# Last three output tiles moved to their own PSUM banks, with early loads of their gate and residual rows

A Trainium2 kernel in raw Bass, reviewed for correctness before it was run.

## The reference

~~~python
import numpy as np
import jax
import jax.numpy as jnp
def _softmax(x, axis=-1):
    return jax.nn.softmax(x, axis=axis)
def _gelu(x):
    return jax.nn.gelu(x, approximate=True)
def _silu(x):
    return jax.nn.silu(x)
def _sigmoid(x):
    return jax.nn.sigmoid(x)
def _layernorm(x, axis=-1, eps=1e-05):
    m = jnp.mean(x, axis=axis, keepdims=True)
    v = jnp.var(x, axis=axis, keepdims=True)
    return (x - m) / jnp.sqrt(v + eps)
def _scatter_add(tgt, idx, src, axis=0):
    return tgt.at[idx].add(src)
def _segment_sum(src, seg, n):
    return jax.ops.segment_sum(src, seg, n)
kernel_name = 'mk_recurrent_d1_jaxref_r8_9edaf7'
def setup_inputs(seed: int=0):
    np.random.seed(seed)
    _w = jnp.asarray
    def _L0_attn_setup():
        import jax, jax.numpy as jnp
        import numpy as np
        import math
        B, S, D = (1, 256, 512)
        H, KV, HD = (32, 8, 128)
        GROUPS = H // KV
        SYS_LEN, IMG_LEN = (35, 72)
        ENH, SUP = (1.5, 0.5)
        ROPE_BASE = 10000.0
        def _rope_cos_sin(seq_len, dtype):
            inv_freq = 1.0 / ROPE_BASE ** (jnp.arange(0, HD, 2, dtype=jnp.float32) / HD)
            pos = jnp.arange(seq_len, dtype=jnp.float32)
            freqs = pos[:, None] * inv_freq[None, :]
            emb = jnp.concatenate([freqs, freqs], axis=-1)
            return (jnp.cos(emb).astype(dtype), jnp.sin(emb).astype(dtype))
        def _rotate_half(x):
            x1, x2 = (x[..., :HD // 2], x[..., HD // 2:])
            return jnp.concatenate([-x2, x1], axis=-1)
        key = jax.random.key(seed)
        ks = jax.random.split(key, 5)
        scale = 0.02
        return {'hidden_states': jax.random.normal(ks[0], (B, S, D), dtype=jnp.float32), 'wq': jax.random.normal(ks[1], (H * HD, D), dtype=jnp.float32) * scale, 'wk': jax.random.normal(ks[2], (KV * HD, D), dtype=jnp.float32) * scale, 'wv': jax.random.normal(ks[3], (KV * HD, D), dtype=jnp.float32) * scale, 'wo': jax.random.normal(ks[4], (D, H * HD), dtype=jnp.float32) * scale}
    _L0_attn_in = _L0_attn_setup()
    def _L0_ffn_setup():
        import jax, jax.numpy as jnp
        import numpy as np
        LORA_SCALE = 16.0 / jnp.sqrt(16.0)
        TOP_K = 2
        key = jax.random.key(seed)
        k1, k2, k3, k4 = jax.random.split(key, 4)
        B_, S, D, O, E, R = (4, 256, 512, 512, 4, 16)
        x = jax.random.normal(k1, (B_, S, D), dtype=jnp.float32)
        router_w = jax.random.normal(k2, (E, D), dtype=jnp.float32) * 0.02
        A = jax.random.normal(k3, (E, R, D), dtype=jnp.float32) * 0.02
        B = jax.random.normal(k4, (O,), dtype=jnp.float32)
        B = jax.random.normal(k4, (E, O, R), dtype=jnp.float32) * 0.02
        return {'x': x, 'router_w': router_w, 'A': A, 'B': B}
    _L0_ffn_in = _L0_ffn_setup()
    _d = {'L0_attn_hidden_states': _L0_attn_in['hidden_states'], 'L0_attn_wq': _L0_attn_in['wq'], 'L0_attn_wk': _L0_attn_in['wk'], 'L0_attn_wv': _L0_attn_in['wv'], 'L0_attn_wo': _L0_attn_in['wo'], 'L0_ffn_router_w': _L0_ffn_in['router_w'], 'L0_ffn_A': _L0_ffn_in['A'], 'L0_ffn_B': _L0_ffn_in['B']}
    _x0 = _d['L0_attn_hidden_states']
    _d['L0_attn_hidden_states'] = jax.random.normal(jax.random.fold_in(jax.random.key(seed), 1), (8, 256, 512), dtype=_x0.dtype)
    del _x0
    return _d
def reference(L0_attn_hidden_states, L0_attn_wq, L0_attn_wk, L0_attn_wv, L0_attn_wo, L0_ffn_router_w, L0_ffn_A, L0_ffn_B):
    def _L0_attn_ref(hidden_states, wq, wk, wv, wo):
        import jax, jax.numpy as jnp
        import numpy as np
        import math
        B, S, D = (1, 256, 512)
        H, KV, HD = (32, 8, 128)
        GROUPS = H // KV
        SYS_LEN, IMG_LEN = (35, 72)
        ENH, SUP = (1.5, 0.5)
        ROPE_BASE = 10000.0
        def _rope_cos_sin(seq_len, dtype):
            inv_freq = 1.0 / ROPE_BASE ** (jnp.arange(0, HD, 2, dtype=jnp.float32) / HD)
            pos = jnp.arange(seq_len, dtype=jnp.float32)
            freqs = pos[:, None] * inv_freq[None, :]
            emb = jnp.concatenate([freqs, freqs], axis=-1)
            return (jnp.cos(emb).astype(dtype), jnp.sin(emb).astype(dtype))
        def _rotate_half(x):
            x1, x2 = (x[..., :HD // 2], x[..., HD // 2:])
            return jnp.concatenate([-x2, x1], axis=-1)
        bsz, q_len, _ = hidden_states.shape
        dt = hidden_states.dtype
        q = (hidden_states @ wq.T).reshape(bsz, q_len, H, HD).transpose(0, 2, 1, 3)
        k = (hidden_states @ wk.T).reshape(bsz, q_len, KV, HD).transpose(0, 2, 1, 3)
        v = (hidden_states @ wv.T).reshape(bsz, q_len, KV, HD).transpose(0, 2, 1, 3)
        cos, sin = _rope_cos_sin(q_len, dt)
        q = q * cos + _rotate_half(q) * sin
        k = k * cos + _rotate_half(k) * sin
        k = jnp.repeat(k, GROUPS, axis=1)
        v = jnp.repeat(v, GROUPS, axis=1)
        scores = jnp.einsum('bhqd,bhkd->bhqk', q, k) / math.sqrt(HD)
        kpos = jnp.arange(q_len)
        key_scale = jnp.where(kpos < SYS_LEN, SUP, jnp.where(kpos < SYS_LEN + IMG_LEN, ENH, 1.0)).astype(dt)
        qpos = jnp.arange(q_len)
        row_sel = (qpos >= SYS_LEN + IMG_LEN)[:, None]
        scale = jnp.where(row_sel, key_scale[None, :], jnp.ones((), dt))
        scores = scores * scale
        causal = jnp.where(qpos[:, None] >= kpos[None, :], 0.0, jnp.finfo(jnp.float32).min)
        scores = scores + causal.astype(dt)
        probs = jax.nn.softmax(scores.astype(jnp.float32), axis=-1).astype(dt)
        attn = jnp.einsum('bhqk,bhkd->bhqd', probs, v)
        attn = attn.transpose(0, 2, 1, 3).reshape(bsz, q_len, H * HD)
        return attn @ wo.T
    def _L0_ffn_ref(x, router_w, A, B):
        import jax, jax.numpy as jnp
        import numpy as np
        LORA_SCALE = 16.0 / jnp.sqrt(16.0)
        TOP_K = 2
        D = x.shape[-1]
        flat = x.reshape(-1, D)
        logits = flat @ router_w.T
        topk_vals, topk_idx = jax.lax.top_k(logits, TOP_K)
        sparse = jnp.full_like(logits, -jnp.inf)
        rows = jnp.arange(logits.shape[0])[:, None]
        sparse = sparse.at[rows, topk_idx].set(topk_vals)
        gates = jax.nn.softmax(sparse, axis=-1)
        mid = jnp.einsum('tf,erf->ter', flat, A)
        all_deltas = jnp.einsum('ter,eor->teo', mid, B) * LORA_SCALE
        delta = jnp.einsum('te,teo->to', gates, all_deltas)
        return delta.reshape(*x.shape[:-1], -1)
    x = L0_attn_hidden_states
    xn = _layernorm(x, axis=-1)
    s = _L0_attn_ref(xn, L0_attn_wq, L0_attn_wk, L0_attn_wv, L0_attn_wo)
    g = _silu(_L0_ffn_ref(xn, L0_ffn_router_w, L0_ffn_A, L0_ffn_B))
    x = x + s * g
    return x
_drawn_inputs = setup_inputs
def setup_inputs(seed=0):
    import zlib
    import numpy as np
    out = dict(_drawn_inputs(seed))
    spreads = {}
    factors = {'L0_attn_wq': 8.0,
     'L0_attn_wk': 8.0,
     'L0_attn_wv': 8.0,
     'L0_attn_wo': 8.0,
     'L0_ffn_router_w': 8.0,
     'L0_ffn_A': 8.0,
     'L0_ffn_B': 8.0}
    for name, (base, spread) in spreads.items():
        noise = np.random.default_rng([zlib.crc32(name.encode()), seed]).standard_normal(out[name].shape)
        drawn = base * np.exp(spread * noise) if base else spread * noise
        out[name] = jnp.asarray(drawn.astype(out[name].dtype))
    for name, factor in factors.items():
        out[name] = (out[name] * factor).astype(out[name].dtype)
    return out
~~~

## The kernel before

This version passed the check below.

Parts that the change does not touch are left out, as marked.

~~~python
from contextlib import ExitStack
import numpy as np
import concourse.bass as bass
from concourse import mybir
F32 = mybir.dt.float32
F32R = mybir.dt.float32r
ALU = mybir.AluOpType
ACT = mybir.ActivationFunctionType
AX = mybir.AxisListType
P = 128
BATCHES, SEQ, DM = 8, 256, 512
HEADS, KV_HEADS, HD = 32, 8, 128
GROUP = HEADS // KV_HEADS
EXPERTS, RANK = 4, 16
LORA_SCALE = 16.0 / 16.0 ** 0.5
SYS_LEN, IMG_LEN, ENHANCE, SUPPRESS = 35, 72, 1.5, 0.5
ROPE_BASE = 10000.0
EPS = 1e-5
TOKENS = BATCHES * SEQ
TILES = TOKENS // P
BLOCK = 2 * SEQ
BLOCKS = TOKENS // BLOCK
BLOCK_TILES = BLOCK // P
UNITS = KV_HEADS * BLOCKS
ITEMS = 4 * UNITS
DC = DM // P
ROWS = P + SEQ
MASKED = 3.0e38
WK, WQ, WV, WO = 0, 1, 5, 6
CHUNKS = 10
AR = EXPERTS * RANK + EXPERTS
T_COSQ, T_SINQ, T_COSK, T_SINK, T_MASK, T_RATIO, T_IDENT = 0, 256, 512, 768, 1024, 1280, 1408
T_COLS = 1536
K, H0, H1, H2, H3 = range(5)
KINDS = ["k", "h0", "h1", "h2", "h3"]
BUF = {K: 0, H0: 1, H1: 0, H2: 1, H3: 1}
V, VT0, VT1 = 5, 6, 7
def build(nc, x, w_seq, a_r, b_t, tables, out):
    g_dram = nc.dram_tensor("gate_scratch", (TILES, P, DM), F32).ap()
# ... lines 40 to 42 left out
    with ctx:
        def sb(name, shape, dt=F32, scope=ctx):
            return scope.enter_context(nc.sbuf_tensor(name, shape, dt))
        def pb(name, shape):
            return ctx.enter_context(nc.psum_tensor(name, shape, F32))
        def sem(name):
            return ctx.enter_context(nc.semaphore(name))
# ... lines 50 to 55 left out
        AR_END = TILES * DM - ffn_bytes // 4 + DC * AR
# ... lines 57 to 151 left out
        ratio_done = sem("ratio_done")
        masked_done = sem("masked_done")
        exp_done = sem("exp_done")
        inv_done = sem("inv_done")
        probs_ready = sem("probs_ready")
        pT_ps = sem("pT_ps")
        pThi_done = sem("pThi_done")
        pT_ready = sem("pT_ready")
        pv_done = sem("pv_done")
        attnhi_done = sem("attnhi_done")
        attn_ready = sem("attn_ready")
        o_done = sem("o_done")
        y_added = sem("y_added")
        y_cleared = sem("y_cleared")
        xg_in = sem("xg_in")
        y_gated = sem("y_gated")
        y_final = sem("y_final")
        out_done = sem("out_done")
        X_FIRST = 2 * BLOCK_TILES
        steps = [("x", t) for t in range(X_FIRST, TILES)]
        for b in range(BLOCKS):
            steps += [("ar", b), ("mt", b)]
        steps += [("route", 0), ("route", 1)]
        for b in range(BLOCKS):
            steps += [("gt", b)] + [("d", BLOCK_TILES * b + t) for t in range(BLOCK_TILES)]
        places = [(0, 1, 3)] + [(0, j, p) for j in (2, 3) for p in (0, 1, 3)]
        places += [(1, j, p) for j in range(4) for p in ((0, 1, 3), (0, 3), (1, 3), (0, 1, 3))[j]]
        places += [(2, 0, 2), (2, 0, 3), (2, 1, 0), (2, 1, 2), (2, 1, 3), (2, 2, 1), (2, 2, 3)]
        places += [(2, 3, p) for p in range(4)] + [(3, 0, p) for p in range(4)]
        places += [(3, 1, 0), (3, 1, 3), (3, 2, 1), (3, 2, 3), (3, 3, 0), (3, 3, 1)]
        side_plan, through_ps = {}, 0
        for place, (what, i) in zip(places, steps):
            side_plan[place] = (what, i, through_ps)
            through_ps += what != "route"
        assert len(places) >= len(steps)
        SIDE_X = TILES - X_FIRST
        def side_uses(u, j, p):
            return sum(1 for at, (what, _, _) in side_plan.items() if at < (u, j, p) and what != "route")
        def wait_side(eng, uses):
            if uses > SIDE_X:
                eng.wait_ge(side_out, uses - SIDE_X)
            elif uses:
                eng.wait_ge(xlo_done, X_FIRST + uses)
        silu_at = {i: before + 1 - SIDE_X for what, i, before in side_plan.values() if what == "d"}
        def side_at(u, j, p):
            return side_plan.get((u, j, p)) if isinstance(u, int) else None
        block = ctx.enter_context(nc.Block())
        FINAL = UNITS - BLOCKS
        LAST = UNITS - 1
        def slots(eng, u):
            return {c: (4 * u + c if isinstance(u, int) else eng.snap(4 * u + c)) for c in range(-4, 6)}
        def units(eng, u):
            return [u + c if isinstance(u, int) or c == 0 else eng.snap(u + c) for c in range(3)]
        def is_unit(u, n):
            return isinstance(u, int) and u == n
        def value(eng, v):
            return v if isinstance(v, int) else eng.snap(v)
        @block.sync
        def _(sp):
            for t in range(BLOCK_TILES):
                sp.dma_start(x_sb[:, t, :], x_t[t, :, :]).then_inc(x0_in[t], 16)
            for c in range(len(landing)):
                sp.dma_start(landing[c], w_seq[c, :, :]).then_inc(raw_in[c % 2], 16)
            for b in range(1, BLOCKS):
                sp.dma_start(x_sb[:, BLOCK_TILES * b:BLOCK_TILES * (b + 1), :],
                             x_t[BLOCK_TILES * b:BLOCK_TILES * (b + 1), :, :].rearrange("t p d -> p t d"))\
                  .then_inc(x_in[b], 16)
            for c in range(len(landing), WO + 2):
                before = c - len(landing) if c < WO else c - 2
                sp.wait_ge(w_ready[before], 1)
                sp.dma_start(raw[:, c % 2, :], w_seq[c, :, :]).then_inc(raw_in[c % 2], 16)
            sp.wait_ge(xpose_done, -(-AR_END // DM))
            sp.dma_start(ar_raw[:, :, :], a_r).then_inc(ar_in, 16)
            def load_chunk(g, c):
                before = (c - 2) % CHUNKS
                sp.wait_ge(w_ready[before], value(sp, g + 1 if c >= 2 else g))
                sp.dma_start(raw[:, c % 2, :], w_seq[value(sp, g * CHUNKS + c), :, :]).then_inc(raw_in[c % 2], 16)
            with sp.Fori(0, KV_HEADS - 1) as g:
                for c in range(WO + 2, CHUNKS):
                    load_chunk(g, c)
                g_next = sp.snap(g + 1)
                for c in range(WO + 2):
                    load_chunk(g_next, c)
            for c in range(WO + 2, CHUNKS):
                load_chunk(KV_HEADS - 1, c)
            for r in range(2):
                sp.wait_ge(gate_out[r], 16 * TILES // 2)
            for c in range(CHUNKS - 2, CHUNKS):
                sp.wait_ge(w_ready[c], KV_HEADS)
            with sp.Fori(0, TILES) as t:
                sp.dma_start(raw[:, 0, :], x_t[t, :, :]).then_inc(xg_in, 16)
                sp.dma_start(raw[:, 1, :], g_dram[t, :, :]).then_inc(xg_in, 16)
                sp.wait_ge(y_final, value(sp, t + 1))
                sp.dma_start(out_t[t, :, :], y_sum[:, t, :]).then_inc(out_done, 16)
            sp.wait_ge(out_done, 16 * TILES)
        @block.gpsimd
        def _(pool):
            nc.gpsimd.memset(minus_half[:, :], -0.5).then_inc(half_done, 1)
            nc.gpsimd.memset(zero[:, :], 0.0).then_inc(zero_done, 1)
            pool.wait_ge(half_done, 1)
            pool.wait_ge(zero_done, 1)
            def inverse_std(b):
                s = slice(BLOCK_TILES * b, BLOCK_TILES * (b + 1))
                pool.wait_ge(vareps_done, b + 1)
                nc.gpsimd.tensor_tensor(rstd[:, s], meanvar[:, s, 1], minus_half[:, s], ALU.pow).then_inc(rstd_done, 1)
            def split(g, c):
                r = c % 2
                pool.wait_ge(raw_in[r], value(pool, 16 * (CHUNKS // 2 * g + c // 2 + 1)))
                nc.gpsimd.tensor_tensor(w_hi[:, c, :], raw[:, r, :], zero[:, 0:1].to_broadcast([P, 512]),
                                        ALU.add).then_inc(whi_done, 1)
                pool.wait_ge(whi_done, value(pool, CHUNKS * g + c + 1))
                nc.gpsimd.tensor_tensor(w_lo[:, c, :], raw[:, r, :], w_hi[:, c, :].bitcast(F32),
                                        ALU.subtract).then_inc(w_ready[c], 1)
            def sin_product(kind, count):
                s = T_SINK if kind == K else T_SINQ
                v = rot[:, BUF[kind], :].rearrange("p (b t) -> p b t", b=2)
                pool.wait_ge(rot_done[kind], count)
                nc.gpsimd.tensor_tensor(v, v, tab[:, s:s + SEQ].unsqueeze(1).to_broadcast([P, 2, SEQ]),
                                        ALU.mult).then_inc(sin_done[kind], 1)
            def first_low(c):
                src = landing[c] if c < len(landing) else raw[:, c % 2, :]
# ... lines 273 to 287 left out
            def group(g, g_next):
                u0 = value(pool, 4 * g)
                for i in range(BLOCKS):
# ... lines 291 to 293 left out
                    for j in range(4):
# ... lines 295 to 319 left out
                        elif (i, j) == (3, 2):
                            pool.wait_ge(proj_done[H3], used)
                            split(g_next, WQ + 3)
                            pool.wait_ge(proj_done[V], used)
# ... lines 324 to 328 left out
        def three_pass(dst, w, x0):
# ... lines 330 to 333 left out
            return mm
        def turn_x(t, bank):
            nc.tensor.wait_ge(norm_done, t + 1)
            for c in range(DC):
                mm = nc.tensor.transpose(bank[:, c * P:(c + 1) * P], x_sb[:, t, c * P:(c + 1) * P], ident)
            return mm.then_inc(xpose_done, 1)
        def pe_side(u, j, p):
            side = side_at(u, j, p)
# ... lines 342 to 348 left out
            if tiles:
                pe.wait_ge(y_added, tiles)
            wait_side(pe, before)
            t0 = BLOCK_TILES * i
            if what == "x":
                pe.wait_ge(norm_done, i + 1)
                for c in range(DC):
                    mm = nc.tensor.transpose(o_ps[:, c * P:(c + 1) * P], x_sb[:, i, c * P:(c + 1) * P], ident)
                mm.then_inc(xpose_done, 1)
            elif what == "ar":
                if i == 0:
                    pe.wait_ge(ar_done, 1)
                    pe.wait_ge(xlo_done, TILES)
                three_pass(o_ps[0:AR, :], lambda w, c: (ar_hi, ar_lo)[w][:, c, :], BLOCK * i).then_inc(side_ps, 1)
            elif what == "mt":
                for t in range(BLOCK_TILES):
                    mm = nc.tensor.transpose(o_ps[:, AR * t:AR * (t + 1)], mid_T[:, t * P:(t + 1) * P],
                                             ident[0:AR, 0:AR])
                mm.then_inc(side_ps, 1)
            elif what == "gt":
                if i == 0:
                    pe.wait_ge(gm_done, 1)
                    pe.wait_ge(bT_in, 16)
                for t in range(BLOCK_TILES):
                    mm = nc.tensor.transpose(o_ps[0:EXPERTS * RANK, t * P:(t + 1) * P],
                                             mid[:, t0 + t, 0:EXPERTS * RANK], ident)
                mm.then_inc(side_ps, 1)
            else:
                t = i % BLOCK_TILES
                nc.tensor.matmul(o_ps[:, :], gm_T[:, t * P:(t + 1) * P], bT[:, :], start=True, stop=True)\
                    .then_inc(side_ps, 1)
        def project(kind, bank, chunk, x0, weights):
            nc.tensor.wait_ge(w_ready[chunk], weights)
            three_pass(bank[:, :], lambda w, c: (w_hi, w_lo)[w][:, chunk, c * P:(c + 1) * P], x0)\
                .then_inc(proj_done[kind], 1)
        def scores(b, hp):
            k0, k1 = slice(SEQ * b, SEQ * b + P), slice(SEQ * b, SEQ * b + SEQ)
            for h in range(2):
# ... lines 387 to 391 left out
                for n, (a, k) in enumerate(((q_hi, k_hi), (q_hi, k_lo), (q_lo, k_hi))):
                    mm = nc.tensor.matmul(s_ps[:, h, 2 * P:], a[:, head, late], k[:, k1], start=(n == 0), stop=(n == 2))
            mm.then_inc(scores_done, 1)
        def prob_value(at, j, v_count, first_items=False):
            pe = nc.tensor
            b = ((j - 1) % 4) // 2
            pe.wait_ge(pT_ready, at(0))
            pe.wait_ge(v_ready[b], v_count)
            if not first_items:
                pe.wait_ge(attn_ready, at(-1))
            full = pv_ps[:, :].rearrange("p (h q) -> p h q", h=2)
            steps = [(full, v_hi, 0, pT_hi, 0), (full[:, :, P:], v_hi, 1, pT_hi, SEQ), (full[:, :, P:], v_hi, 1, pT_lo, SEQ),
                     (full[:, :, P:], v_lo, 1, pT_hi, SEQ), (full, v_hi, 0, pT_lo, 0), (full, v_lo, 0, pT_hi, 0)]
            for i, (dst, v, kb, p, c) in enumerate(steps):
                mm = nc.tensor.matmul(dst, v[:, 2 * b + kb, :], p[:, :, c:c + (P if kb else SEQ)], start=(i == 0), stop=(i == 5))
            mm.then_inc(pv_done, 1)
        def output_tile(at, j, first_tile=False):
            pe = nc.tensor
            b, t = ((j - 3) % 4) // 2, ((j - 3) % 4) % 2
            pe.wait_ge(attn_ready, at(-1 if t == 0 else -2))
            if not first_tile:
                pe.wait_ge(y_added, at(-3))
            rows = slice(SEQ * b + P * t, SEQ * b + P * (t + 1))
            for h in range(GROUP):
                for i, (a, w) in enumerate(((attn_hi, w_hi), (attn_hi, w_lo), (attn_lo, w_hi))):
                    mm = nc.tensor.matmul(o_ps[:, :], a[:, h, rows], w[:, WO + h, :], start=(h == 0 and i == 0),
                                          stop=(h == GROUP - 1 and i == 2))
            mm.then_inc(o_done, 1)
        def pe_unit(u):
            pe = nc.tensor
            first, last = is_unit(u, 0), is_unit(u, LAST)
            c0, c1, c2 = units(pe, u)
            n4 = slots(pe, u)
            x_own = value(pe, (u % BLOCKS) * BLOCK)
            x_next = value(pe, ((u + 1) % BLOCKS) * BLOCK)
            w_own = value(pe, u // BLOCKS + 1)
            w_next = value(pe, (u + 1) // BLOCKS + 1)
            for j in range(4):
                n = n4[j]
                def tile_out():
                    if first and j < 3:
                        return
                    if j == 3:
                        for h in range(GROUP):
                            pe.wait_ge(w_ready[WO + h], w_own)
                    if isinstance(u, int) and u < BLOCKS:
                        wait_side(pe, side_uses(u, j, 2 if j != 2 else 0))
                    output_tile(lambda c: n4[j + c], j, first_tile=first)
                if j == 2:
                    tile_out()
                pe_side(u, j, 0)
                if j == 0:
                    pe.wait_ge(cos_done[H2], c1)
                    pe.wait_ge(cos_done[H1], c1)
                    project(H3, bank_a, WQ + 3, x_own, w_own)
                    pe_side(u, j, 1)
                    project(V, bank_b, WV, x_own, w_own)
                elif j in (1, 2):
                    pe.wait_ge(vT_done, c1)
                    if j == 1:
                        pe.wait_ge(cos_done[H3], c1)
                    else:
                        pe.wait_ge(v_ready[0], c1)
                    for kb in range(2):
                        t = 2 * (j - 1) + kb
                        mm = nc.tensor.transpose(bank_a[:, kb * P:(kb + 1) * P], v_T[:, t * P:(t + 1) * P], ident)
                    mm.then_inc(proj_done[VT0 if j == 1 else VT1], 1)
                    if not last:
                        if j == 1:
                            if isinstance(u, int) and u < BLOCKS - 1:
                                pe.wait_ge(xlo_done, BLOCK_TILES * (u + 2))
                            project(K, bank_b, WK, x_next, w_next)
                        else:
                            pe.wait_ge(cos_done[K], c2)
                            project(H0, bank_b, WQ, x_next, w_next)
                    pe_side(u, j, 1)
                elif not last:
                    pe.wait_ge(v_ready[1], c1)
                    project(H1, bank_a, WQ + 1, x_next, w_next)
                    pe_side(u, j, 1)
                    pe.wait_ge(cos_done[H0], c2)
                    project(H2, bank_b, WQ + 2, x_next, w_next)
                if j != 2:
                    tile_out()
                if not (first and j == 0):
                    prob_value(lambda c: n4[j + c], j, v_count=c1 if j > 0 else c0, first_items=first and j == 1)
                pe_side(u, j, 2)
                pe.wait_ge(probs_ready, n4[j + 1])
                if not (first and j == 0):
                    pe.wait_ge(pT_ready, n)
                for h in range(2):
                    for s in range(ROWS // P):
                        mm = nc.tensor.transpose(t_ps[:, h, s * P:(s + 1) * P], probs[:, h, s * P:(s + 1) * P], ident)
                mm.then_inc(pT_ps, 1)
                pe_side(u, j, 3)
                if not (last and j == 3):
                    pe.wait_ge(masked_done, n4[j + 1])
                    if j == 0:
                        pe.wait_ge(q_ready[H2], c1)
                        pe.wait_ge(q_ready[H3], c1)
                    elif j == 1:
                        pe.wait_ge(k1_ready, c1)
                    elif j == 3:
                        for kind in (K, H0, H1):
                            pe.wait_ge(q_ready[kind], c2)
                    scores(b=((j + 1) % 4) // 2, hp=(j + 1) % 2)
        @block.tensor
        def _(pe):
# ... lines 500 to 502 left out
            pe.wait_ge(xlo_done, BLOCK_TILES)
            project(K, bank_b, WK, 0, 1)
            project(H0, bank_a, WQ, 0, 1)
            pe.wait_ge(cos_done[K], 1)
            project(H1, bank_b, WQ + 1, 0, 1)
            pe.wait_ge(cos_done[H0], 1)
            project(H2, bank_a, WQ + 2, 0, 1)
            for t in range(BLOCK_TILES, 2 * BLOCK_TILES):
                turn_x(t, first_banks[t % BLOCK_TILES])
            for kind in (K, H0, H1):
                pe.wait_ge(q_ready[kind], 1)
            scores(0, 0)
            for u in range(BLOCKS):
                pe_unit(u)
            with pe.Fori(BLOCKS, LAST) as u:
                pe_unit(u)
            pe_unit(LAST)
            n = 4 * UNITS
            for m in range(n, n + 3):
                output_tile(lambda c: m + c, m % 4)
                if m == n:
                    prob_value(lambda c: m + c, 0, v_count=UNITS)
        def x_high(t, bank):
            nc.scalar.wait_ge(xpose_done, t + 1)
            nc.scalar.activation(xT_hi[:, :, t * P:(t + 1) * P], bank.rearrange("p (c t) -> p c t", c=DC),
                                 ACT.Copy).then_inc(xhi_done, 1)
        def store_silu(t):
            nc.scalar.wait_ge(side_out, silu_at[t])
            nc.scalar.dma_start(g_dram[t, :, :], silu[:, t % 2, :]).then_inc(gate_out[t % 2], 16)
        def act_side(u, j, p):
            side = side_at(u, j, p)
            if side is None:
                return
            act = nc.scalar
            what, i, before = side
            if what == "x":
                x_high(i, o_ps[:, :])
                if i == TILES - 1:
                    nc.scalar.wait_ge(xpose_done, TILES)
                    nc.scalar.dma_start(bT[:, :], b_t).then_inc(bT_in, 16)
            elif what == "ar":
                act.wait_ge(side_ps, before + 1 - SIDE_X)
                nc.scalar.activation(mid_T[:, :], o_ps[0:AR, :], ACT.Copy).then_inc(side_out, 1)
            elif what == "route" and i == 1:
                act.wait_ge(gate_shift, 1)
                nc.scalar.activation(gate[:, :, :], gate[:, :, :], ACT.Exp).then_inc(gate_exp, 1)
            elif what == "gt":
                act.wait_ge(side_ps, before + 1 - SIDE_X)
                nc.scalar.activation(gm_T[:, :], o_ps[0:EXPERTS * RANK, :], ACT.Copy).then_inc(side_out, 1)
            elif what == "d":
                if i >= 1:
                    store_silu(i - 1)
                act.wait_ge(side_ps, before + 1 - SIDE_X)
                if i >= 2:
                    act.wait_ge(gate_out[i % 2], 16 * (i // 2))
                nc.scalar.activation(silu[:, i % 2, :], o_ps[:, :], ACT.Tanh).then_inc(tanh_done, 1)
        def swap_halves(kind, bank, count, before, before_count):
            act = nc.scalar
            act.wait_ge(proj_done[kind], count)
            if before is not None:
                act.wait_ge(sum_done[before], before_count)
            r = rot[:, BUF[kind], :]
            half = HD // 2
            nc.scalar.activation(r[0:half, :], bank[half:HD, :], ACT.Copy)
            nc.scalar.activation(r[half:HD, :], bank[0:half, :], ACT.Copy).then_inc(rot_done[kind], 1)
        def q_high(kind, count, used):
            act = nc.scalar
            act.wait_ge(sum_done[kind], count)
            if used is not None:
                act.wait_ge(scores_done, used)
            nc.scalar.activation(q_hi[:, kind - H0, :], cosx[:, BUF[kind], :], ACT.Copy).then_inc(qhi_done[kind], 1)
        def k_high(b, count, used):
            act = nc.scalar
            act.wait_ge(sum_done[K], count)
            if used is not None:
                act.wait_ge(scores_done, used)
            s = slice(SEQ * b, SEQ * (b + 1))
            nc.scalar.activation(k_hi[:, s], k_full[:, s], ACT.Copy).then_inc((qhi_done[K], khi1_done)[b], 1)
        def v_high(b, count, used):
            act = nc.scalar
            act.wait_ge(proj_done[VT0 + b], count)
            if used is not None:
                act.wait_ge(pv_done, used)
# ... lines 586 to 595 left out
        def act_unit(u):
# ... lines 597 to 600 left out
            for j in range(4):
# ... lines 602 to 605 left out
                else:
                    act.wait_ge(pT_ps, n)
                nc.scalar.activation(probs[:, :, 0:P], s_ps[:, :, P:2 * P], ACT.Copy).then_inc(hilo_done, 1)
                act_side(u, j, 0)
                if j == 0:
# ... lines 611 to 630 left out
                if j == 0:
                    act.wait_ge(proj_done[V], c1)
                    if not first:
                        act.wait_ge(proj_done[VT1], c0)
                    nc.scalar.activation(v_T[:, :], bank_b[:, :], ACT.Copy).then_inc(vT_done, 1)
                    q_high(H3, c1, None if first else n4[0])
                elif j == 1 and not last:
# ... lines 638 to 658 left out
        def _(act):
# ... lines 660 to 673 left out
            first_high(WQ + 3)
            swap_halves(H0, bank_a, 1, None, None)
            k_high(0, 1, None)
            act.wait_ge(raw_in[1], 48)
            first_high(WV)
            q_high(H0, 1, None)
            swap_halves(H1, bank_b, 1, K, 1)
            q_high(H1, 1, None)
            swap_halves(H2, bank_a, 1, H0, 1)
            for t in range(BLOCK_TILES, 2 * BLOCK_TILES):
                x_high(t, first_banks[t % BLOCK_TILES])
            k_high(1, 1, None)
            for u in range(BLOCKS):
                act_unit(u)
            with act.Fori(BLOCKS, LAST) as u:
                act_unit(u)
            act_unit(LAST)
            attn_high(4 * UNITS, 0)
        def statistics(b):
            dve = nc.vector
            if b:
                dve.wait_ge(x_in[b], 16)
            s = slice(BLOCK_TILES * b, BLOCK_TILES * (b + 1))
            for i in range(BLOCK_TILES):
                if b == 0:
                    dve.wait_ge(x0_in[i], 16)
                ins = nc.vector.bn_stats(stats[:, i, :], x_sb[:, BLOCK_TILES * b + i, :])
            ins.then_inc(stat_done, 1)
            dve.wait_ge(stat_done, b + 1)
            for i in range(BLOCK_TILES):
                ins = nc.vector.bn_aggr(meanvar[:, BLOCK_TILES * b + i, :], stats[:, i, :])
            ins.then_inc(aggr_done, 1)
            dve.wait_ge(aggr_done, b + 1)
            nc.vector.tensor_scalar(meanvar[:, s, 1], meanvar[:, s, 1], EPS, None, ALU.add).then_inc(vareps_done, 1)
        def normalise(b):
            nc.vector.wait_ge(rstd_done, b + 1)
            for t in range(BLOCK_TILES * b, BLOCK_TILES * (b + 1)):
                nc.vector.tensor_scalar(x_sb[:, t, :], x_sb[:, t, :], meanvar[:, t, 0:1], rstd[:, t:t + 1],
                                        ALU.subtract, ALU.mult).then_inc(norm_done, 1)
        def x_low(t, bank):
            s = slice(t * P, (t + 1) * P)
            nc.vector.wait_ge(xhi_done, t + 1)
# ... lines 716 to 724 left out
        def dve_side(u, j, p):
# ... lines 726 to 740 left out
            elif what == "d":
                dve.wait_ge(tanh_done, i + 1)
                nc.vector.scalar_tensor_tensor(out=silu[:, i % 2, :], in0=silu[:, i % 2, :], scalar=1.0,
                                               in1=o_ps[:, :], op0=ALU.add, op1=ALU.mult).then_inc(side_out, 1)
        wide = lambda v: v.unsqueeze(2).to_broadcast([P, TILES, EXPERTS])
        gate_steps = [0]
# ... lines 747 to 750 left out
        def route_choose():
# ... lines 752 to 772 left out
            link(nc.vector.tensor_reduce(gmax[:, :], logits, AX.X, ALU.max))
            tt(gate[:, :, :], logits, wide(gmax[:, :]), ALU.subtract).then_inc(gate_shift, 1)
        def route_weigh():
            tt, ts = nc.vector.tensor_tensor, nc.vector.tensor_scalar
# ... lines 777 to 785 left out
            ins.then_inc(gm_done, 1)
        def cos_product(kind, bank, count, old=None, old_count=None):
            s = T_COSK if kind == K else T_COSQ
            if old is not None:
                nc.vector.wait_ge(q_ready[old], old_count)
            nc.vector.wait_ge(rot_done[kind], count)
            nc.vector.tensor_tensor(cosx[:, BUF[kind], :].rearrange("p (b t) -> p b t", b=2),
                                    bank[:, :].rearrange("p (b t) -> p b t", b=2),
                                    tab[:, s:s + SEQ].unsqueeze(1).to_broadcast([P, 2, SEQ]),
                                    ALU.mult).then_inc(cos_done[kind], 1)
        def rotate(kind, count):
            nc.vector.wait_ge(sin_done[kind], count)
            nc.vector.wait_ge(cos_done[kind], count)
            dst = k_full[:, :] if kind == K else cosx[:, BUF[kind], :]
            nc.vector.tensor_tensor(dst, cosx[:, BUF[kind], :], rot[:, BUF[kind], :], ALU.add)\
                .then_inc(sum_done[kind], 1)
        def q_low(kind, count):
            nc.vector.wait_ge(qhi_done[kind], count)
            h = kind - H0
            nc.vector.tensor_tensor(q_lo[:, h, :], cosx[:, BUF[kind], :], q_hi[:, h, :].bitcast(F32), ALU.subtract)\
                .then_inc(q_ready[kind], 1)
        def k_low(b, count):
            nc.vector.wait_ge((qhi_done[K], khi1_done)[b], count)
            s = slice(SEQ * b, SEQ * (b + 1))
            nc.vector.tensor_tensor(k_lo[:, s], k_full[:, s], k_hi[:, s].bitcast(F32), ALU.subtract)\
                .then_inc((q_ready[K], k1_ready)[b], 1)
        def v_low(b, count):
            nc.vector.wait_ge(vhi_done[b], count)
            nc.vector.tensor_tensor(v_lo[:, 2 * b:2 * b + 2, :], bank_a[:, 0:SEQ].rearrange("p (k d) -> p k d", k=2),
                                    v_hi[:, 2 * b:2 * b + 2, :].bitcast(F32), ALU.subtract).then_inc(v_ready[b], 1)
        def attn_low(n, j):
            i = (j - 1) % 4
            nc.vector.wait_ge(attnhi_done, n)
            s = (slice(None), slice(2 * (i % 2), 2 * (i % 2) + 2), slice(SEQ * (i // 2), SEQ * (i // 2 + 1)))
            nc.vector.tensor_tensor(attn_lo[s], pv_ps[:, :].rearrange("p (h q) -> p h q", h=2),
                                    attn_hi[s].bitcast(F32), ALU.subtract).then_inc(attn_ready, 1)
        def turned_low(n):
            nc.vector.wait_ge(pThi_done, n)
            nc.vector.tensor_tensor(pT_lo[:, :, :], t_ps[:, :, 0:ROWS], pT_hi[:, :, :].bitcast(F32),
                                    ALU.subtract).then_inc(pT_ready, 1)
        def add_tile(at, tile, final=None, start=False):
            dve = nc.vector
            y = y_sum[:, tile, :]
            dve.wait_ge(o_done, at(-2))
            if start:
                nc.vector.tensor_copy(y, o_ps[:, :]).then_inc(y_added, 1)
                return
            nc.vector.tensor_tensor(y, o_ps[:, :], y, ALU.add).then_inc(y_added, 1)
            if final is None:
                return
            dve.wait_ge(y_added, at(-2))
            dve.wait_ge(xg_in, value(dve, 32 * (final + 1)))
            nc.vector.tensor_tensor(y, y, raw[:, 1, :], ALU.mult).then_inc(y_gated, 1)
            dve.wait_ge(y_gated, value(dve, final + 1))
            nc.vector.tensor_tensor(y, y, raw[:, 0, :], ALU.add).then_inc(y_final, 1)
        def dve_unit(u, final_from=4):
            dve = nc.vector
            first, last = is_unit(u, 0), is_unit(u, LAST)
            c0, c1, c2 = units(dve, u)
            n4 = slots(dve, u)
            tiles = [value(dve, (4 * u + (j + TILES - 3)) % TILES) for j in range(4)]
            for j in range(4):
                n = n4[j]
                def tile_in():
                    if not (first and j < 3):
                        add_tile(lambda c: n4[j + c], tiles[j], n4[j] - 3 - 4 * FINAL if j >= final_from else None,
                                 start=isinstance(u, int) and u < BLOCKS)
                if not (first and j <= 1):
                    attn_low(n4[j - 1], j - 1)
                dve.wait_ge(hilo_done, n4[j + 1])
                early = probs[:, :, 0:P]
                nc.vector.tensor_tensor(early, s_ps[:, :, 0:P], early, ALU.add).then_inc(early_done, 1)
                def masked(h, qt):
                    s = slice(P * qt, P * qt + P * (qt + 1))
# ... lines 860 to 866 left out
                nc.vector.tensor_tensor(early, early, tab[:, T_RATIO:T_RATIO + P].unsqueeze(1).to_broadcast([P, 2, P]),
                                        ALU.mult).then_inc(ratio_done, 1)
                masked(1, 1)
                dve.wait_ge(tables_in, 16)
# ... lines 871 to 939 left out
        def _(dve):
# ... lines 941 to 957 left out
            for u in range(BLOCKS):
                dve_unit(u)
            for i in range(2):
                dve.wait_ge(gate_out[i], 16 * TILES // 2)
            nc.vector.memset(y_sum[:, TILES - 3:TILES, :], 0.0).then_inc(y_cleared, 1)
            dve.wait_ge(y_cleared, 1)
            with dve.Fori(BLOCKS, FINAL) as u:
                dve_unit(u)
            dve_unit(FINAL, final_from=3)
            with dve.Fori(FINAL + 1, LAST) as u:
                dve_unit(u, final_from=0)
            dve_unit(LAST, final_from=0)
            n = 4 * UNITS
            attn_low(n - 1, 3)
            turned_low(n)
            for n in range(n, n + 3):
                if n == 4 * UNITS:
                    attn_low(n, 0)
                add_tile(lambda c: n + c, (n - 3) % TILES, n - 3 - 4 * FINAL)
def kernel(**inputs):
    import concourse.bacc as bacc
    from concourse.bass_utils import run_bass_kernel_spmd
    f32 = np.float32
    x = np.ascontiguousarray(inputs["L0_attn_hidden_states"]).reshape(TOKENS, DM)
    turn = lambda w: np.asarray(w).reshape(KV_HEADS, -1, HD, DC, P).transpose(0, 1, 4, 3, 2).reshape(KV_HEADS, -1, P, 512)
    wo = np.asarray(inputs["L0_attn_wo"]).T.reshape(KV_HEADS, GROUP, HD, DM)
    w_seq = np.ascontiguousarray(np.concatenate(
        [turn(inputs["L0_attn_wk"]), turn(inputs["L0_attn_wq"]), turn(inputs["L0_attn_wv"]), wo], axis=1)
        .reshape(KV_HEADS * CHUNKS, P, 512))
    ar = np.concatenate([np.asarray(inputs["L0_ffn_A"]).reshape(EXPERTS * RANK, DM),
                         np.asarray(inputs["L0_ffn_router_w"])], axis=0)
    a_r = np.ascontiguousarray(ar.reshape(AR, DC, P).transpose(2, 1, 0))
    b_t = np.ascontiguousarray(np.asarray(inputs["L0_ffn_B"]).transpose(0, 2, 1).reshape(EXPERTS * RANK, DM))
    inv_freq = (f32(1.0) / f32(ROPE_BASE) ** (np.arange(0, HD, 2, dtype=f32) / f32(HD))).astype(f32)
# ... lines 992 to 1003 left out
    args = [nc.dram_tensor(name, a.shape, mybir.dt.from_np(a.dtype), kind="ExternalInput").ap()
            for name, a in arrays.items()]
    out = nc.dram_tensor("out", (TOKENS, DM), F32, kind="ExternalOutput").ap()
# ... lines 1007 to 1010 left out
~~~

## The change

The end of the kernel drained three output-projection tiles one after another through the single bank `o_ps`, each waiting for the previous add. The change sends them to `bank_a`, `bank_b` and half of `s_ps`, which the last unit no longer needs, and moves the first of the three into the last slot of `pe_unit(LAST)`. Gate and residual rows for the last two tiles are fetched early on the scalar queue into the idle `cosx` and `rot` buffers. The sync loop therefore stops loading two tiles sooner and only stores those two results.

~~~diff
--- before.py
+++ after.py
@@ -163,8 +163,9 @@
         o_done = sem("o_done")
         y_added = sem("y_added")
         y_cleared = sem("y_cleared")
         xg_in = sem("xg_in")
+        late_in = [sem(f"late_in{i}") for i in range(2)]
         y_gated = sem("y_gated")
         y_final = sem("y_final")
         out_done = sem("out_done")
         X_FIRST = 2 * BLOCK_TILES
@@ -194,8 +195,9 @@
                 eng.wait_ge(xlo_done, X_FIRST + uses)
         silu_at = {i: before + 1 - SIDE_X for what, i, before in side_plan.values() if what == "d"}
         def side_at(u, j, p):
             return side_plan.get((u, j, p)) if isinstance(u, int) else None
+        late_banks = [bank_a, bank_b, s_ps[:, 0, :]]
         block = ctx.enter_context(nc.Block())
         FINAL = UNITS - BLOCKS
         LAST = UNITS - 1
         def slots(eng, u):
@@ -237,12 +239,15 @@
             for r in range(2):
                 sp.wait_ge(gate_out[r], 16 * TILES // 2)
             for c in range(CHUNKS - 2, CHUNKS):
                 sp.wait_ge(w_ready[c], KV_HEADS)
-            with sp.Fori(0, TILES) as t:
+            with sp.Fori(0, TILES - 2) as t:
                 sp.dma_start(raw[:, 0, :], x_t[t, :, :]).then_inc(xg_in, 16)
                 sp.dma_start(raw[:, 1, :], g_dram[t, :, :]).then_inc(xg_in, 16)
                 sp.wait_ge(y_final, value(sp, t + 1))
+                sp.dma_start(out_t[t, :, :], y_sum[:, t, :]).then_inc(out_done, 16)
+            for t in range(TILES - 2, TILES):
+                sp.wait_ge(y_final, t + 1)
                 sp.dma_start(out_t[t, :, :], y_sum[:, t, :]).then_inc(out_done, 16)
             sp.wait_ge(out_done, 16 * TILES)
         @block.gpsimd
         def _(pool):
@@ -404,18 +409,18 @@
                      (full[:, :, P:], v_lo, 1, pT_hi, SEQ), (full, v_hi, 0, pT_lo, 0), (full, v_lo, 0, pT_hi, 0)]
             for i, (dst, v, kb, p, c) in enumerate(steps):
                 mm = nc.tensor.matmul(dst, v[:, 2 * b + kb, :], p[:, :, c:c + (P if kb else SEQ)], start=(i == 0), stop=(i == 5))
             mm.then_inc(pv_done, 1)
-        def output_tile(at, j, first_tile=False):
+        def output_tile(at, j, first_tile=False, bank=o_ps):
             pe = nc.tensor
             b, t = ((j - 3) % 4) // 2, ((j - 3) % 4) % 2
             pe.wait_ge(attn_ready, at(-1 if t == 0 else -2))
-            if not first_tile:
+            if not first_tile and bank is o_ps:
                 pe.wait_ge(y_added, at(-3))
             rows = slice(SEQ * b + P * t, SEQ * b + P * (t + 1))
             for h in range(GROUP):
                 for i, (a, w) in enumerate(((attn_hi, w_hi), (attn_hi, w_lo), (attn_lo, w_hi))):
-                    mm = nc.tensor.matmul(o_ps[:, :], a[:, h, rows], w[:, WO + h, :], start=(h == 0 and i == 0),
+                    mm = nc.tensor.matmul(bank[:, :], a[:, h, rows], w[:, WO + h, :], start=(h == 0 and i == 0),
                                           stop=(h == GROUP - 1 and i == 2))
             mm.then_inc(o_done, 1)
         def pe_unit(u):
             pe = nc.tensor
@@ -475,8 +480,11 @@
                     tile_out()
                 if not (first and j == 0):
                     prob_value(lambda c: n4[j + c], j, v_count=c1 if j > 0 else c0, first_items=first and j == 1)
                 pe_side(u, j, 2)
+                if last and j == 3:
+                    pe.wait_ge(v_ready[1], c1)
+                    output_tile(lambda c: n + 1 + c, 0, bank=bank_a)
                 pe.wait_ge(probs_ready, n4[j + 1])
                 if not (first and j == 0):
                     pe.wait_ge(pT_ready, n)
                 for h in range(2):
@@ -517,12 +525,11 @@
             with pe.Fori(BLOCKS, LAST) as u:
                 pe_unit(u)
             pe_unit(LAST)
             n = 4 * UNITS
-            for m in range(n, n + 3):
-                output_tile(lambda c: m + c, m % 4)
-                if m == n:
-                    prob_value(lambda c: m + c, 0, v_count=UNITS)
+            prob_value(lambda c: n + c, 0, v_count=UNITS)
+            output_tile(lambda c: n + 1 + c, 1, first_tile=True, bank=late_banks[1])
+            output_tile(lambda c: n + 2 + c, 2, bank=late_banks[2])
         def x_high(t, bank):
             nc.scalar.wait_ge(xpose_done, t + 1)
             nc.scalar.activation(xT_hi[:, :, t * P:(t + 1) * P], bank.rearrange("p (c t) -> p c t", c=DC),
                                  ACT.Copy).then_inc(xhi_done, 1)
@@ -687,8 +694,13 @@
                 act_unit(u)
             with act.Fori(BLOCKS, LAST) as u:
                 act_unit(u)
             act_unit(LAST)
+            act.wait_ge(q_ready[H3], UNITS)
+            for i in range(2):
+                t = TILES - 2 + i
+                nc.scalar.dma_start(rot[:, i, :], x_t[t, :, :]).then_inc(late_in[i], 16)
+                nc.scalar.dma_start(cosx[:, i, :], g_dram[t, :, :]).then_inc(late_in[i], 16)
             attn_high(4 * UNITS, 0)
         def statistics(b):
             dve = nc.vector
             if b:
@@ -822,23 +834,25 @@
         def turned_low(n):
             nc.vector.wait_ge(pThi_done, n)
             nc.vector.tensor_tensor(pT_lo[:, :, :], t_ps[:, :, 0:ROWS], pT_hi[:, :, :].bitcast(F32),
                                     ALU.subtract).then_inc(pT_ready, 1)
-        def add_tile(at, tile, final=None, start=False):
+        def add_tile(at, tile, final=None, start=False, bank=o_ps, source=None):
             dve = nc.vector
             y = y_sum[:, tile, :]
+            gate, residual, arrived, count = source or (raw[:, 1, :], raw[:, 0, :], xg_in,
+                                                        None if final is None else value(dve, 32 * (final + 1)))
             dve.wait_ge(o_done, at(-2))
             if start:
                 nc.vector.tensor_copy(y, o_ps[:, :]).then_inc(y_added, 1)
                 return
-            nc.vector.tensor_tensor(y, o_ps[:, :], y, ALU.add).then_inc(y_added, 1)
+            nc.vector.tensor_tensor(y, bank[:, :], y, ALU.add).then_inc(y_added, 1)
             if final is None:
                 return
             dve.wait_ge(y_added, at(-2))
-            dve.wait_ge(xg_in, value(dve, 32 * (final + 1)))
-            nc.vector.tensor_tensor(y, y, raw[:, 1, :], ALU.mult).then_inc(y_gated, 1)
+            dve.wait_ge(arrived, count)
+            nc.vector.tensor_tensor(y, y, gate, ALU.mult).then_inc(y_gated, 1)
             dve.wait_ge(y_gated, value(dve, final + 1))
-            nc.vector.tensor_tensor(y, y, raw[:, 0, :], ALU.add).then_inc(y_final, 1)
+            nc.vector.tensor_tensor(y, y, residual, ALU.add).then_inc(y_final, 1)
         def dve_unit(u, final_from=4):
             dve = nc.vector
             first, last = is_unit(u, 0), is_unit(u, LAST)
             c0, c1, c2 = units(dve, u)
@@ -969,12 +983,13 @@
             dve_unit(LAST, final_from=0)
             n = 4 * UNITS
             attn_low(n - 1, 3)
             turned_low(n)
-            for n in range(n, n + 3):
-                if n == 4 * UNITS:
+            for i in range(3):
+                if i == 1:
                     attn_low(n, 0)
-                add_tile(lambda c: n + c, (n - 3) % TILES, n - 3 - 4 * FINAL)
+                source = (cosx[:, i - 1, :], rot[:, i - 1, :], late_in[i - 1], 32) if i else None
+                add_tile(lambda c: n + i + c, TILES - 3 + i, n + i - 3 - 4 * FINAL, bank=late_banks[i], source=source)
 def kernel(**inputs):
     import concourse.bacc as bacc
     from concourse.bass_utils import run_bass_kernel_spmd
     f32 = np.float32
~~~

## The check

The check is the build for the chip, then a run in the instruction-level simulator with its race detector on. The run must end, and the outputs must be finite and agree with the reference within bounds. The ways it can end:

A. it passes
B. a data race: two accesses to the same memory (SBUF, PSUM or DRAM) that nothing orders, a PSUM bank conflict among them
C. a semaphore race: a wait that different increments can meet, or an increment or clear that is not ordered with a wait and can change what the wait sees
D. deadlock or hang: instructions wait on each other for ever, whether the build finds the cycle, the simulator stops, or the run times out
E. NaN or inf turns up in an output or on the way
F. wrong values: finite, but they differ from the reference by more than the check allows
G. a read of memory that was never written or still holds another tile's data, or an access out of bounds
H. the build refuses the kernel: no space, an operand or instruction that the hardware rules do not allow, or a check of the builder such as low-precision accumulation
I. the chip stops the program with an error

## The review, before the run

Constants: UNITS = 32, LAST = 31, FINAL = 28, TILES = 16, and n = 128 in the tails. The moved tiles are m = 128, 129 and 130.

**`bank_a` (m = 128).** In unit 31 it holds the H3 projection, then the two V transposes. The `not last` guard removes `project(H1, bank_a, ...)`. The last readers are `v_high(1)` and `v_low(1)`. `pe.wait_ge(v_ready[1], c1)` with c1 = 32 covers both, since `v_low` waits for `vhi_done`. `prob_value` at j = 3 has b = 1 and already waits for the same count, so no new cycle appears. The tile reads rows of batch 0 and needs `attn_ready` 126, which `prob_value` in that slot has also waited for. `attn_high` and `attn_low` are writing batch 1 rows then. `tile_out` earlier in the slot waited for the WO weights.

**`bank_b` (m = 129).** Its last content is the V projection, read by the `v_T` copy. PE waited `vT_done` at 32 in slot j = 1, and the K, H0 and H2 projections are skipped when `last`.

**`s_ps[:, 0, :]` (m = 130).** `scores` writes `s_ps[:, h, 2 * P:]` from 256 keys, so a row is 512 wide and the slice is one full bank. This is the place that deserves the least trust, because the last slot skips `masked_done`. PE has still waited `probs_ready` 128 for the final transposes, and those probabilities derive from every read of `s_ps`. It then waits for `pT_ready` 128 and for `attn_ready` 128, which DVE raises in `attn_low(n, 0)`, after all its score work. The scalar copy out of `s_ps` is ordered through `hilo_done`.

**`o_done` and `y_added`.** Tile order is unchanged, so `o_done` is m − 2: 126, 127 and 128. `add_tile` waits for exactly these. Dropping the `y_added` wait for a bank other than `o_ps` is sound, since each late bank is written once. DVE's own `y_added` waits are met by its own increments.

**`rot` and `cosx`.** Buffer 1 ends with H3 and buffer 0 with H1. `act.wait_ge(q_ready[H3], UNITS)` follows `q_low(H3)`, hence `rotate(H3)`, its sine product and `q_high(H3)`. For H1, PE waits `q_ready[H1]` at 32 in slot 123, and the scalar engine later waits `pT_ps` 127. Both buffers are therefore free when the DMAs are issued. The shapes are 2 × 512, which match DM.

**`g_dram`.** Before the loads, the visible scalar-side waits reach only 112 on each `gate_out`. DVE waits for both at 128 before the `y_sum` memset, long before the 32nd `q_ready[H3]`. The stores of tiles 14 and 15 are therefore ordered before the reload by a transitive chain.

**Load semaphores.** Each `late_in[i]` receives two increments of 16, and DVE waits for 32, the whole total. `Fori(0, TILES - 2)` raises `xg_in` to 14 × 32 = 448. The tile 13 add has final = 13 and waits for 448.

**Output stores.** Trip 13 needs `y_final` 14, then the static stores need 15 and 16. There are sixteen stores, which match `out_done` 256.

**Progress.** DVE runs `attn_low(127)`, `turned_low(128)`, add 128, `attn_low(128)`, add 129 and add 130. Add 128 needs m = 128, which PE issued before its final transposes, and trip 13's loads, which follow `y_final` 13 from m = 127. PE's `prob_value` needs only `attn_ready` 127, `pT_ready` 128 and `v_ready[1]` 32. No circular wait is found.

**Indices and values.** i = 0, 1, 2 gives tiles 13, 14, 15 and finals 13, 14, 15. `late_in[0]` carries tile 14 in both `rot[:, 0]` and `cosx[:, 0]`. The row selectors for j = 0, 1, 2 are batch/half (0,1), (1,0) and (1,1). The gate multiply still precedes the residual add.

**Build.** `count` is snapped only when `source` is absent and `final` is set. Its live range is slightly longer, within the same iteration. Two semaphores are added. `late_banks[2]` is an access pattern, and `bank[:, :]` suits it.

Remaining risk lies in unshown allocation and masking lines, and in a detector that ignores transitive order.

A 0.87, B 0.06, C 0.01, D 0.02, E 0.005, F 0.015, G 0.005, H 0.01, I 0.005.

Forecast: A.

## The result

The version passed the check.

## Which parts matter

Each of these was run through the same check:

- the change without its part at lines 241 to 245 (from `with sp.Fori(0, TILES) as t:`) of the kernel before: failed with a data race ("RaceCondition: Single-core race (core 0) / WRITE(raw) without proper synchronization with prior op WRITE(raw) that updates xg_in to 464, but this WRITE only waited on xg_in >= 448. Both are SDMA packets (numbered per (queue, engine) ring, over the whole run, in the order their producers registered them): prior is packets on HWDGE queue of SP (qSPDynamicHW) engines 0,1,2,3,4,5,6,7,8,9,10,11,12,13,14,15 (#130 on engine 0); current is packets on HWDGE queue of SP (qSPDynamicHW) engines 0,1,2,3,4,5,6,7,8,9,10,11,12,13,14,15 (#133 on engine 0): same ring (eng")
- the change without its part at lines 833 to 976 (from `nc.vector.tensor_tensor(y, o_ps[:, :], y, ALU.add).then_inc(y_added, 1`) of the kernel before: deadlocked ("DeadlockException: Deadlock detected! / simulate(): machine quiescent with 8 timeline(s) still parked — deadlock: /   core 0 I-198: parked on SemWait { wait: SyncWait { sync_type: semaphore, id: 211, ant_name: Some("y_final"), wait_mode: sem_ge_imm, wait_value: Some(15), wait_reg: None }, receive_overhead_ns: 0 }")

## Why

For the gate and residual loads the change has two halves that must agree. SP stops loading tiles 14 and 15, and DVE stops waiting for those loads on `xg_in`. Each run with a part left out removes one half; the second also puts DVE's adds back on `o_ps`.

**SP loop shortened.** Trips 0 to 13 of `with sp.Fori(0, TILES - 2) as t:` raise `xg_in` to 14 × 32 = 448, and the add of tile 13 waits for 32 × 14 = 448. With the old 16-trip loop kept, the check reported a race on `raw`: a prior write taking `xg_in` to 464 against a write that "only waited on xg_in >= 448". 464 is 448 + 16, the first load of trip 14.

The later write is the trip 15 load into `raw[:, 0, :]`. SP reaches it after `y_final` 15, but the add of tile 14 now waits for `late_in[0]`, so nobody has waited for trip 14's loads. Both writes are on the same ring, and that did not order them. The Trainium skill, page "DMA: Bandwidth & Descriptors", says the same of two DMAs through one engine.

**DVE half.** With the part from line 833 left out, DVE keeps the `xg_in` wait and the old tail. In SP's code order, all 28 load DMAs come first, ending at 448, then `sp.wait_ge(y_final, t + 1)` with t = 14. The DVE tail adds 128, 129 and 130 in that order. Add 128 is tile 13, needs 448 and gives `y_final` 14. Add 129 is tile 14 and needs 32 × 15 = 480.

SP is the only source of `xg_in` and has no load left, so DVE never passes that wait and SP never sees `y_final` 15. The message shows the SP side, parked on `y_final` 15. DVE's own wait is worked out from the code.

**New load buffers.** `act.wait_ge(q_ready[H3], UNITS)` stands before the DMAs into `rot` and `cosx`. It follows `q_low(H3)`, the last use of buffer 1. Buffer 0 ended with H1, which reaches ACT through PE's `q_ready` wait in unit 30 and ACT's later `pT_ps` wait. Issuing the loads before H3 is finished could overwrite operands still in use (not run). Each `late_in[i]` gets 16 + 16 and is waited at the full 32; a wait for 16 could be met by parts of both loads (not run).

**Gate rows.** DVE waits for both `gate_out` semaphores at 128 before its `y_sum` memset, and so before the 32nd `q_ready[H3]`. This orders the stores to `g_dram` before ACT reads them back.

**PSUM banks.** Output 128 (tile 13) goes to `bank_a` after `pe.wait_ge(v_ready[1], c1)`, so after `v_low(1)`. `bank_b` last held V, and PE waited for `vT_done` at 32. `s_ps[:, 0, :]` is written for output 130 (tile 15) after `probs_ready` 128 and `attn_ready` 128, both later than DVE's score reads. Skipping `y_added` is sound because each late bank receives one output tile. Sending output 128 to `o_ps` without that wait could overwrite output 127 before its add (not run).

**Order of the DVE tail.** Adds are in order 128, 129, 130, matching `o_done` 126, 127 and 128. `attn_low(n, 0)` runs before add 129, whose projection needs `attn_ready` 128. Putting it after that add would leave PE waiting for DVE and DVE for PE (not run).

The runs do not test the PSUM reuse or the `q_ready[H3]` wait separately. The mask, `act_unit` and allocation lines are partly left out, and no timing is shown.

## On a chip

The pass does not show that no two engines meet in one PSUM bank and quadrant on the chip, which the Trainium skill, page "PSUM — Partial Sum Buffer", says raises an error and can return wrong data. The lines that allocate `bank_a`, `bank_b` and `s_ps` are left out, so their separate banks rest on the pass and on the shapes. Nothing shown covers speed or numerics on a chip.

## The review in hindsight

The forecast was right. The steps that the failed runs bear on are these counts: `Fori(0, TILES - 2)` "raises `xg_in` to 14 × 32 = 448", and the tile 13 add waits for 448. The two runs with a part left out fail at that number, one just beyond 448 and the other on a wait that 448 cannot meet.

The review treated the two halves as counts that match. It did not say that keeping the two extra trips would race on `raw`, although that is the reason the SP loop had to shorten.

One stated worry can be settled from the first failed run. The review left risk in "a detector that ignores transitive order". SP never waits on `xg_in` in its code, yet the message credits its write with `xg_in >= 448`. That knowledge can only have come through DVE's `y_final`, so the detector does follow such chains.

The place it trusted least, `s_ps[:, 0, :]`, was closed by a chain of waits that holds on the lines shown. No run tests that chain alone.

## What to carry to other kernels

When a consumer moves to a new semaphore, look at every producer that relied on that consumer's old wait. A load left running on the old path may be waited for by nobody, and its buffer's next load then races with it even on the same ring. In the other direction, count the old semaphore's final value: a consumer left behind with a wait above it never proceeds. Do both counts for the last trips, where loop bounds and waits have to agree.
